# A change to a kernel

A Trainium2 kernel in Tile for eight cores. Each change is traced through the code before it is run; then its result is given, and at the end why.

## The inputs

From the reference program:

~~~python
kernel_name = 'mk_prb_d1_jaxref_r4_321df6'
_drawn_inputs = setup_float32
def setup_float32(seed: int=0):
    np.random.seed(seed)
    _w = jnp.asarray
    def _L0_attn_setup():
        import jax, jax.numpy as jnp
        import numpy as np
        NUM_HEADS = 16
        ROPE_BASE = 10000.0
        def _rotate_half(x):
            half = x.shape[-1] // 2
            x1, x2 = (x[..., :half], x[..., half:])
            return jnp.concatenate((-x2, x1), axis=-1)
        def _rope_cos_sin(seq_len, dim, dtype):
            inv_freq = 1.0 / ROPE_BASE ** (jnp.arange(0, dim, 2, dtype=jnp.float32) / dim)
            t = jnp.arange(seq_len, dtype=jnp.float32)
            freqs = jnp.einsum('i,j->ij', t, inv_freq)
            emb = jnp.concatenate((freqs, freqs), axis=-1)
            return (emb.astype(dtype), None)
        key = jax.random.key(0)
        k1, k2, k3 = jax.random.split(key, 3)
        B, S, D = (4, 256, 512)
        return {'hidden_states': jax.random.normal(k1, (B, S, D), dtype=jnp.float32), 'w_qkv': jax.random.normal(k2, (3 * D, D), dtype=jnp.float32) * 0.02, 'b_qkv': jax.random.normal(k3, (3 * D,), dtype=jnp.float32) * 0.02}
    _L0_attn_in = _L0_attn_setup()
    def _L0_ffn_setup():
        import jax, jax.numpy as jnp
        import numpy as np
        GROUP_SIZE = 64
        def ternary_quant(w_fp32, g=GROUP_SIZE):
            w = w_fp32.astype(jnp.bfloat16)
            w_g = w.reshape(-1, g)
            scale = jnp.clip(jnp.mean(jnp.abs(w_g), axis=-1, keepdims=True), 1e-08, None)
            q = jnp.clip(jnp.round(w_g / scale), -1, 1)
            w_hat = (q * scale).reshape(w.shape)
            return w + jax.lax.stop_gradient(w_hat - w)
        def rms_norm(x):
            eps = jnp.finfo(x.dtype).eps.astype(jnp.float32)
            xf = x.astype(jnp.float32)
            inv = jax.lax.rsqrt(jnp.mean(xf * xf, axis=-1, keepdims=True) + eps)
            return (xf * inv).astype(x.dtype)
        key = jax.random.key(0)
        k1, k2, k3 = jax.random.split(key, 3)
        B, S, D = (2, 512, 512)
        H = 4 * D
        x = jax.random.normal(k1, (B, S, D), dtype=jnp.float32).astype(jnp.bfloat16)
        w_gate_up = jax.random.normal(k2, (2 * H, D), dtype=jnp.float32) * 0.02
        w_proj = jax.random.normal(k3, (D, H), dtype=jnp.float32) * 0.02
        return {'x': x, 'w_gate_up': w_gate_up, 'w_proj': w_proj}
    _L0_ffn_in = _L0_ffn_setup()
    _d = {'L0_attn_hidden_states': _L0_attn_in['hidden_states'], 'L0_attn_w_qkv': _L0_attn_in['w_qkv'], 'L0_attn_b_qkv': _L0_attn_in['b_qkv'], 'L0_ffn_w_gate_up': _L0_ffn_in['w_gate_up'], 'L0_ffn_w_proj': _L0_ffn_in['w_proj']}
    _x0 = _d['L0_attn_hidden_states']
    _d['L0_attn_hidden_states'] = jax.random.normal(jax.random.fold_in(jax.random.key(0), 1), (1, 4096, 512), dtype=_x0.dtype)
    del _x0
    return _d
def setup_float32(seed=0):
    import zlib
    import numpy as np
    out = dict(_drawn_inputs(seed))
    spreads = {}
    factors = {'L0_attn_w_qkv': 2.983, 'L0_attn_b_qkv': 3.284}
    for name, (base, spread) in spreads.items():
        noise = np.random.default_rng([zlib.crc32(name.encode()), seed]).standard_normal(out[name].shape)
        drawn = base * np.exp(spread * noise) if base else spread * noise
        out[name] = jnp.asarray(drawn.astype(out[name].dtype))
    for name, factor in factors.items():
        out[name] = (out[name] * factor).astype(out[name].dtype)
    return out
def setup_inputs():
    return {k: jnp.asarray(v).astype(jnp.bfloat16) for k, v in setup_float32(0).items()}
~~~

## The kernel

This version passes the check below. Parts that the changes do not touch are left out, as marked.

~~~python
import math
import numpy as np
import concourse.bass as bass
from concourse import mybir
F32 = mybir.dt.float32
BF = mybir.dt.bfloat16
I32 = mybir.dt.int32
ALU = mybir.AluOpType
ACT = mybir.ActivationFunctionType
AX = mybir.AxisListType
ENG = mybir.EngineType
GROUPS = [list(range(8))]
EIGHT = ("core_a", "core_b", "hbm")
S, D, HD = 4096, 512, 32
SCALE = 1.0 / math.sqrt(HD)
TOP = 86.0
PAIR_LIMIT = (TOP / SCALE) ** 2 * 0.97
VS = 2.0 ** -20
L_LOW, L_HIGH, L_FLOOR = VS * math.exp(-50.0), VS * math.exp(TOP - 0.5), 1e-32
# ... lines 20 to 29 left out
def rope_tables():
    inv = 1.0 / 10000.0 ** (np.arange(0, HD, 2, dtype=np.float32) / HD)
    ang = np.arange(S, dtype=np.float32)[None, :] * inv.astype(np.float32)[:, None]
# ... lines 33 to 36 left out
def kernel(tc, ins, outs):
# ... lines 38 to 40 left out
    wqkv, bqkv = ins["L0_attn_w_qkv"], ins["L0_attn_b_qkv"]
    wgu_in, wp_in = ins["L0_ffn_w_gate_up"], ins["L0_ffn_w_proj"]
# ... lines 43 to 46 left out
    id_d = nc.inline_tensor(np.eye(128).astype(ml_dtypes.bfloat16), name="ident")
    bones_d = nc.inline_tensor(np.kron(np.eye(4), np.ones((32, 1))).astype(ml_dtypes.bfloat16), name="bones")
    PSUM = bass.MemoryType.PSUM
    with (
        tc.tile_pool(name="const", bufs=1) as cp,
        tc.tile_pool(name="work", bufs=2) as wk,
        tc.tile_pool(name="pp", bufs=6) as ppool,
        tc.tile_pool(name="psS", bufs=3, space=PSUM) as psS,
        tc.tile_pool(name="psV", bufs=1, space=PSUM) as psV,
        tc.tile_pool(name="psF", bufs=1, space=PSUM) as psF,
        tc.tile_pool(name="scratch", bufs=1, space=bass.MemoryType.DRAM) as dp,
    ):
        xT = [cp.tile([128, 8, 4, 128], BF, name=f"xT{i}") for i in range(4)]
        orecv = [xT[s // 2][:, 4 * (s % 2):4 * (s % 2) + 4].rearrange("p r k t -> p (r k t)").rearrange("p (r f) -> p r f", r=8)
                 for s in range(8)]
        wgu = cp.tile([128, 4, 8, 4, 128], BF, name="wgu")
        wp = cp.tile([128, 8, 2, 512], BF, name="wp")
        frecv = [cp.tile([128, 8, 64], BF, name=f"frecv{i}") for i in range(4)]
        fsend = [cp.tile([128, 8, 64], BF, name=f"fsend{i}") for i in range(4)]
        QK = cp.tile([128, S], BF, name="QK")
        KQ = cp.tile([128, S], BF, name="KQ")
        V = cp.tile([128, 32, 2, 33], BF, name="V")
        hT = cp.tile([128, 16, 512], BF, name="hT")
        xn, gu_raw, gu_q, guT = (hT[:, 4 * a:4 * a + 4, :] for a in range(4))
        mine = cp.tile([128, 4, 4, 128], BF, name="mine")
        xt = cp.tile([128, 4, 512], BF, name="xt")
        attn = cp.tile([128, 8, 256], BF, name="attn")
        qk_d = dp.tile([128, S], BF, name="qk_d")
        wp_raw = cp.tile([128, 4, 256], BF, name="wp_raw")
        wp_q = cp.tile([128, 4, 256], BF, name="wp_q")
        wpT = cp.tile([128, 2, 512], BF, name="wpT")
        ident = cp.tile([128, 128], BF, name="ident")
        bones = cp.tile([128, 4], BF, name="bones")
        wq_raw = cp.tile([128, 512], BF, name="wq_raw")
        wv_raw = cp.tile([64, 512], BF, name="wv_raw")
        wA = cp.tile([128, 4, 128], BF, name="wA")
        wV = cp.tile([128, 4, 64], BF, name="wV")
        bqk = cp.tile([128, 1], BF, name="bqk")
        bcol = cp.tile([128, 1], F32, name="bcol")
        bv = cp.tile([128, 64], BF, name="bv")
        bvs = cp.tile([128, 64], F32, name="bvs")
        mhalf = cp.tile([128, 4], F32, name="mhalf")
        cmask = cp.tile([128, 2, 128], F32, name="cmask")
        onesrow = cp.tile([1, 128], BF, name="onesrow")
        ones32 = cp.tile([128, 128], F32, name="ones32")
# ... lines 92 to 98 stand in the diff
        cnt = cp.tile([128, 1], I32, name="cnt")
        order = tc.manual_schedule()
# ... lines 101 to 134 stand in the diff
        nc.vector.memset(run[:], 0.0)
        nc.vector.memset(gfin[:], 1.0)
        coll = tc.collective(
            replica_groups=GROUPS, sems=21,
            shared_outs=[*(t[:] for t in xT), wgu[:], wp[:], *(t[:] for t in frecv)])
        with coll as cc:
            def gather(sem, dst, src, dst_tile):
                inc = cc.remote_dma_broadcast_einops(dst, src, remote_sem=cc.sems[sem], repeat="R p f -> S p R f")
                cc.wait_inc(cc.sems[sem], inc, acquire=[dst_tile])
            tq = psS.tile([128, 4, 128], BF, name="tq", tag="S")
            for kd in range(4):
                nc.tensor.transpose(tq[:, kd, :], wq_raw[:, 128 * kd:128 * kd + 128], ident[:])
            tv = psS.tile([128, 4, 64], BF, name="tv", tag="S")
            for kd in range(4):
                nc.tensor.transpose(tv[:, kd, :], wv_raw[:, 128 * kd:128 * kd + 128], ident[0:64, 0:64])
            nc.scalar.copy(wA[:], tq[:])
            nc.scalar.activation(wV[:], tv[:], ACT.Copy, scale=VS)
            mvs = []
            def ln_stats(i):
                st = wk.tile([128, 6], F32, name="st")
                mv = wk.tile([128, 2], F32, name="mv", bufs=4)
                nc.vector.bn_stats(st[:], xt[:, i, :])
                nc.vector.bn_aggr(mv[:], st[:])
                nc.vector.tensor_scalar(mv[:, 1:2], mv[:, 1:2], LN_EPS, None, op0=ALU.add)
                nc.gpsimd.tensor_tensor(rstd[:, i:i + 1], mv[:, 1:2], mhalf[:, 0:1], op=ALU.pow)
                mvs.append(mv)
            def ln_apply(i):
                nc.vector.tensor_scalar(xn[:, i, :], xt[:, i, :], mvs[i][:, 0:1], rstd[:, i:i + 1],
                                        op0=ALU.subtract, op1=ALU.mult)
                tp = psS.tile([128, 4, 128], BF, name="tp", tag="S")
                for kd in range(4):
                    nc.tensor.transpose(tp[:, kd, :], xn[:, i, 128 * kd:128 * kd + 128], ident[:])
                nc.scalar.copy(mine[:, i, :, :], tp[:])
            def send_x(i):
                gather(i, xT[i][:].rearrange("p r k t -> p r (k t)"), mine[:, i, :, :].rearrange("p k t -> p (k t)"), xT[i][:])
            quant = {}
            def quant_a(key, raw, qt, n):
                g = n // 64
                src = raw.rearrange("p (g e) -> p g e", e=64)
                sc = cp.tile([128, g], F32, name=f"sc{key}")
                scb = cp.tile([128, g], BF, name=f"scb{key}")
                inv = cp.tile([128, g], F32, name=f"inv{key}")
                nc.vector.tensor_reduce(sc[:], src, axis=AX.X, op=ALU.add, apply_absolute_value=True)
                nc.vector.tensor_scalar(scb[:], sc[:], 1.0 / 64, 1e-8, op0=ALU.mult, op1=ALU.max)
                nc.vector.reciprocal(inv[:], scb[:])
                q = qt.rearrange("p (g e) -> p g e", e=64)
                nc.gpsimd.tensor_tensor(q, src, inv[:].unsqueeze(2).to_broadcast([128, g, 64]), op=ALU.mult)
                quant[key] = (qt, q, scb, g)
            def quant_b(key):
                qt, q, scb, g = quant[key]
                nc.vector.tensor_scalar(qt, qt, MAGIC, MAGIC, op0=ALU.add, op1=ALU.subtract)
                nc.vector.tensor_scalar(qt, qt, 1.0, -1.0, op0=ALU.min, op1=ALU.max)
                nc.gpsimd.tensor_tensor(q, q, scb[:].unsqueeze(2).to_broadcast([128, g, 64]), op=ALU.mult)
            def gu_send(m):
                tw = psF.tile([128, 4, 128], BF, name="tw", tag="F")
                for kd in range(4):
                    nc.tensor.transpose(tw[:, kd, :], gu_q[:, m, 128 * kd:128 * kd + 128], ident[:])
                dst = guT[:, m, :].rearrange("p (k t) -> p k t", k=4)
                nc.scalar.copy(dst, tw[:])
                gather(4 + m, wgu[:, m].rearrange("p r k t -> p r (k t)"), guT[:, m, :], wgu[:, m])
            def wp_send():
                for hb in range(2):
                    tw = psF.tile([128, 4, 128], BF, name="tw", tag="F")
                    for m in range(4):
# ... lines 199 to 237 stand in the diff
                    for kd in range(4):
                        nc.tensor.matmul(ps[:, r, :], xT[i][:, r, kd, :], wV[:, kd, :], start=kd == 0, stop=kd == 3)
# ... lines 240 to 277 stand in the diff
                ps = psF.tile([128, 512], F32, name="ps", tag="F")
                for kd in range(4):
                    nc.tensor.matmul(ps[:], wgu[:, m, r, kd, :], mine[:, :, kd, :], start=kd == 0, stop=kd == 3)
                gc = wk.tile([128, 512], F32, name="gc")
                nc.vector.tensor_copy(gc[:], ps[:])
                gates_m1[k] = gc
            def ffn_act(k):
                gc = gates_m1[k]
                th = wk.tile([128, 512], F32, name="th")
                nc.scalar.activation(th[:], gc[:], ACT.Tanh, scale=0.5)
                m1 = wk.tile([128, 512], F32, name="m1")
                nc.vector.scalar_tensor_tensor(m1[:], th[:], 1.0, gc[:], op0=ALU.add, op1=ALU.mult)
                gates_m1[k] = m1
            def ffn_up(k):
                m, r = k // 4, k % 4
                hi = 4 * r + m
                ps = psF.tile([128, 512], F32, name="ps", tag="F")
                for kd in range(4):
                    nc.tensor.matmul(ps[:], wgu[:, m, 4 + r, kd, :], mine[:, :, kd, :], start=kd == 0, stop=kd == 3)
                nc.vector.scalar_tensor_tensor(hT[:, hi, :], gates_m1[k][:], 0.5, ps[:], op0=ALU.mult, op1=ALU.mult)
                if k == 0:
                    nc.gpsimd.tensor_tensor(ssacc[:], hT[:, hi, :], hT[:, hi, :], op=ALU.mult)
                else:
                    hsq = wk.tile([128, 512], F32, name="hsq")
                    nc.gpsimd.tensor_tensor(hsq[:], hT[:, hi, :], hT[:, hi, :], op=ALU.mult)
                    nc.gpsimd.tensor_tensor(ssacc[:], ssacc[:], hsq[:], op=ALU.add)
            def ffn_ss():
                ps = psF.tile([128, 4], F32, name="ps", tag="F")
                for tt in range(4):
                    nc.tensor.matmul(ps[:, tt:tt + 1], ssacc[:, 128 * tt:128 * tt + 128], ones32[:, 0:1], start=True, stop=True)
                ssm = wk.tile([128, 4], F32, name="ssm")
                nc.vector.tensor_scalar(ssm[:], ps[:], 1.0 / 2048, RMS_EPS, op0=ALU.mult, op1=ALU.add)
                nc.gpsimd.tensor_tensor(rr[:], ssm[:], mhalf[:], op=ALU.pow)
            proj_ps = {}
            def ffn_proj(tt, part):
                if part == 0:
                    proj_ps[tt] = psF.tile([128, 512], F32, name="ps", tag="F")
                ps = proj_ps[tt]
                for m in range(4 * part, 4 * part + 4):
                    nc.tensor.matmul(ps[:], hT[:, m, 128 * tt:128 * tt + 128], wp[:, m // 2, m % 2, :], start=m == 0, stop=m == 15)
                if part == 3:
                    nc.vector.scalar_tensor_tensor(fsend[tt][:], ps[:].rearrange("p (s f) -> p s f", s=8), rr[:, tt:tt + 1],
                                                   xt[:, tt, :].rearrange("p (s f) -> p s f", s=8), op0=ALU.mult, op1=ALU.add)
                    inc = cc.remote_dma_broadcast_einops(frecv[tt][:], fsend[tt][:], remote_sem=cc.sems[9 + tt], rearrange="R p S f -> S p R f")
                    cc.wait_inc(cc.sems[9 + tt], inc, acquire=[frecv[tt][:]])
            units = []
            for s in range(8):
                units += [(s, "A", 4 * s), (s, "B", 4 * s + 1), (s, "C", 4 * s + 2)]
                units += [(s, "full", kb) for kb in range(4 * s)]
            n_units = len(units)
            last = {u[0]: n for n, u in enumerate(units)}
            probs = {}
            def segs(u):
                s, kind, kb = u
                if kind in ("full", "A"):
                    return [(kb, 0, 0)]
# ... lines 334 to 340 stand in the diff
                    s = u[0]
                    g = 64 * (n % 2)
                    kt, qt = (KQ, QK) if g == 0 else (QK, KQ)
                    ps = psS.tile([128, 2, 512], F32, name="sc", tag="S")
                    tiles[n] = ps
                    for h in range(2):
                        p0 = g + 32 * h
                        for kb, qb, col in segs(u):
                            w = 128 * (4 - qb)
                            nc.tensor.matmul(ps[:, h, col:col + w], kt[p0:p0 + 32, 128 * kb:128 * kb + 128],
                                             qt[p0:p0 + 32, 512 * s + 128 * qb:512 * s + 512],
                                             start=True, stop=True, tile_position=(p0, 0))
                for n in ns:
                    u = units[n]
                    ps = tiles[n]
                    if u[1] != "full":
# ... lines 357 to 369 stand in the diff
                s = u[0]
                P = probs.pop(n)
                first = s not in acc
                if first:
                    acc[s] = psV.tile([128, 4, 2, 33], F32, name="acc")
                a = acc[s]
                done = n == last[s]
                for kb, qb0, col in segs(u):
                    for h in range(2):
                        for qb in range(qb0, 4):
                            c = col + 128 * (qb - qb0)
                            nc.tensor.matmul(a[:, qb, h, :], P[:, h, c:c + 128], V[:, kb, h, :],
                                             start=first, stop=(done and h == 1 and qb == 3), skip_group_check=True)
                            first = False
                if s == 7 and u[1] == "C":
                    nc.vector.tensor_copy(lall[:, 56:64].rearrange("p (q h) -> p q h", q=4), a[:, :, :, 32])
                if done:
                    av = wk.tile([128, 4, 2, 33], F32, name="av")
                    nc.vector.tensor_copy(av[:], a[:])
                    l = av[:, :, :, 32]
                    if s < 7:
                        nc.vector.tensor_copy(lall[:, 8 * s:8 * s + 8].rearrange("p (q h) -> p q h", q=4), l)
                    rl = wk.tile([128, 4, 2, 1], F32, name="rl")
                    nc.vector.tensor_scalar(rl[:, :, :, 0], l, L_FLOOR, None, op0=ALU.max)
                    nc.vector.reciprocal(rl[:], rl[:])
                    if s == 7:
                        nc.vector.tensor_scalar(rl[:], rl[:], gfin[:], None, op0=ALU.mult)
                    nc.vector.tensor_tensor(attn[:, s, :].rearrange("p (q h d) -> p q h d", q=4, h=2), av[:, :, :, 0:32],
                                            rl[:].to_broadcast([128, 4, 2, 32]), op=ALU.mult)
            def flag():
                lm = wk.tile([128, 2], F32, name="lm")
                nc.vector.tensor_reduce(lm[:, 0:1], lall[:], axis=AX.X, op=ALU.min)
                nc.vector.tensor_reduce(lm[:, 1:2], lall[:], axis=AX.X, op=ALU.max)
                nc.vector.tensor_scalar(lm[:, 0:1], lm[:, 0:1], L_LOW, None, op0=ALU.is_lt)
                nc.vector.tensor_scalar(lm[:, 1:2], lm[:, 1:2], L_HIGH, None, op0=ALU.is_gt)
                nv = wk.tile([1, 1], F32, name="nv")
                nc.vector.tensor_scalar(nv[:], run[:], PAIR_LIMIT, None, op0=ALU.is_gt)
                ps = psF.tile([128, 1], F32, name="ps", tag="F")
# ... lines 408 to 412 left out
            def safe_path():
# ... lines 414 to 421 left out
                    nc.sync.dma_start(out=ka[:, h, :], in_=qk_d[64 + 32 * h:96 + 32 * h, :])
                kidx = mine[:].rearrange("p i k t -> p (i k t)").bitcast(F32)
                mk = xt[:].rearrange("p i c -> p (i c)").bitcast(F32)
                qidx = wk.tile([128, 4], F32, name="qidx", bufs=1)
                nc.gpsimd.iota(kidx, pattern=[[1, 1024]], base=0, channel_multiplier=0, allow_small_or_imprecise_dtypes=True)
                nc.gpsimd.iota(qidx[:], pattern=[[-1024, 4]], base=0, channel_multiplier=1, allow_small_or_imprecise_dtypes=True)
                av_ = attn[:].rearrange("p s f -> p (s f)")
                with tc.For_i(0, 32, 1) as qb:
                    for h in range(2):
                        p0 = 32 * h
                        for c in range(4):
                            ps = psS.tile([128, 2, 512], F32, name="sc", tag="S")
                            for e in range(2):
                                k0 = 1024 * c + 512 * e
                                nc.tensor.matmul(ps[:, e, :], qa[:, h, bass.ds(qb * 128, 128)], ka[:, h, k0:k0 + 512], start=True, stop=True)
                            nc.vector.tensor_scalar(mk, kidx, qidx[:, c:c + 1], -1e30, op0=ALU.is_gt, op1=ALU.mult)
                            nc.vector.scalar_tensor_tensor(sc[:, 1024 * c:1024 * c + 1024], ps[:].rearrange("p e f -> p (e f)"), SCALE,
                                                           mk, op0=ALU.mult, op1=ALU.add)
                        mxr = wk.tile([128, 1], F32, name="mxr")
                        nc.vector.tensor_reduce(mxr[:], sc, axis=AX.X, op=ALU.max)
                        nc.vector.tensor_scalar(mxr[:], mxr[:], -1.0, None, op0=ALU.mult)
                        nc.scalar.activation(P, sc, ACT.Exp, bias=mxr[:])
                        for c in range(4):
                            tp = psS.tile([128, 8, 128], BF, name="tp", tag="S")
                            for e in range(8):
                                nc.tensor.transpose(tp[:, e, :], P[:, 1024 * c + 128 * e:1024 * c + 128 * e + 128], ident[:])
                            nc.vector.tensor_copy(PT[:, 8 * c:8 * c + 8, :], tp[:])
                        o = psF.tile([128, 33], F32, name="o", tag="F")
                        for k in range(32):
                            nc.tensor.matmul(o[:], PT[:, k, :], V[:, k, h, :], start=k == 0, stop=k == 31)
                        rl = wk.tile([128, 1], F32, name="rlf")
                        nc.vector.reciprocal(rl[:], o[:, 32:33])
                        nc.vector.tensor_scalar(av_[:, bass.ds(qb * 64 + p0, 32)], o[:, 0:32], rl[:], None, op0=ALU.mult)
                    nc.vector.tensor_scalar(qidx[:], qidx[:], 128.0, None, op0=ALU.add)
# ... lines 456 to 462 stand in the diff
            def store(s):
                with nc.allow_non_contiguous_dma(reason="128-byte runs"):
                    for qb in range(4):
# ... lines 466 to 513 stand in the diff
            aux = {}
            seq = []
# ... lines 516 to 526 stand in the diff
                    seq.append(("v", int(tok[1]), lambda i=int(tok[1]): v_chunk(i, psF, "F")))
                elif tok == "f":
                    k = sum(1 for e in seq if e[0] == "gate")
                    seq.append(("gate", k, lambda k=k: ffn_gate(k)))
                    seq.append(("up", k, lambda k=k: ffn_up(k)))
                elif tok == "ss":
                    seq.append(("ss", 0, ffn_ss))
                else:
                    for part in range(4):
                        seq.append(("p", 0, lambda tt=int(tok[1]), part=part: ffn_proj(tt, part)))
            first_b = 1
# ... lines 538 to 553 stand in the diff
            queue = [2]
            checked = False
            sent = 0
            stored = 0
# ... lines 558 to 567 stand in the diff
                    pv(n)
                    if units[n][0] == 7 and units[n][1] == "C":
                        flag_b = max(b + 1, end_main)
                queue = ns
                if b in main:
# ... lines 573 to 579 stand in the diff
                    checked = True
                    cv = nc.values_load(cnt[0:1, 0:1], min_val=0, max_val=1000)
                    with tc.If(cv > 0):
                        safe_path()
                if checked and sent < 7:
                    finish(sent)
                    sent += 1
                    if sent - stored > 3:
                        store(stored)
                        stored += 1
            for n in queue:
                pv(n)
            while sent < 8:
                finish(sent)
                sent += 1
            while stored < 8:
                store(stored)
                stored += 1
            order.__exit__(None, None, None)
~~~

## The check

Each version is built for the chip and then run in the instruction-level simulator with its race detector on. The run must end, and the outputs must be finite and agree with the reference within bounds. A version can fail by a data race, a semaphore race, a deadlock, NaN or inf, wrong values, a read of memory that it has not written, or a refusal by the build. The simulator fills memory that was never written with NaN and refuses most reads of bytes that still belong to an earlier tile. Tile gives a tile its slot at its first write; tiles of one tag take their slots in the order in which the code first writes them, while other ready work may be reordered; a deadlock over slots is found when the kernel is built.

## Change 1, to the kernel above

~~~diff
--- before.py
+++ after.py
@@ -92,7 +92,7 @@
         ssacc = cp.tile([128, 512], F32, name="ssacc")
         rr = cp.tile([128, 4], F32, name="rr")
         rstd = cp.tile([128, 4], F32, name="rstd")
-        kp = cp.tile([1, 5, 2], F32, name="kp")
+        kp = cp.tile([1, 2], F32, name="kp")
         run = cp.tile([1, 1], F32, name="run")
         lall = cp.tile([128, 64], F32, name="lall")
         gfin = cp.tile([128, 1], F32, name="gfin")
@@ -101,34 +101,34 @@
         order.__enter__()
         pid = nc.sync.partition_id()
         nc.gpsimd.memset(mhalf[:], -0.5)
-        for i in range(4):
-            nc.sync.dma_start(out=xt[:, i, :], in_=x[0, bass.ds(pid * 128 + i * 1024, 128), :])
+        x4 = x[0].rearrange("(i t) c -> t i c", i=4)
+        nc.sync.dma_start(out=xt[:, 0, :], in_=x4[bass.ds(pid * 128, 128), 0, :])
+        nc.sync.dma_start(out=xt[:, 1:4, :], in_=x4[bass.ds(pid * 128, 128), 1:4, :])
         nc.scalar.dma_start(out=ident[:], in_=id_d[:, :])
         wsrc = wqkv[:, :].rearrange("(h t d) c -> t h d c", h=2, t=3)
-        for h in range(2):
-            for t in range(2):
-                nc.scalar.dma_start(out=wq_raw[64 * t + 32 * h:64 * t + 32 * h + 32, :], in_=wsrc[t, h])
-        for h in range(2):
-            nc.scalar.dma_start(out=wv_raw[32 * h:32 * h + 32, :], in_=wsrc[2, h])
+        for t in range(2):
+            nc.scalar.dma_start(out=wq_raw[64 * t:64 * t + 64, :], in_=wsrc[t])
+        nc.scalar.dma_start(out=wv_raw[:], in_=wsrc[2])
         cs = [None] * 8
         def load_cs(j):
-            cs[j] = wk.tile([128, 2, 512], BF, name="cs", bufs=3)
+            cs[j] = wk.tile([128, 2, 512], BF, name="cs", bufs=4)
             nc.sync.dma_start(out=cs[j][:, 0, :], in_=cos_d[:, 512 * j:512 * j + 512])
             nc.sync.dma_start(out=cs[j][:, 1, :], in_=sin_d[:, 512 * j:512 * j + 512])
         with nc.allow_non_contiguous_dma(reason="bias columns"):
+            bsrc = bqkv[:].rearrange("(h t d) -> t h d", h=2, t=3)
             for t in range(2):
-                for h in range(2):
-                    b0 = 96 * h + 32 * t
-                    nc.scalar.dma_start(out=bqk[64 * t + 32 * h:64 * t + 32 * h + 32, :], in_=bqkv[b0:b0 + 32].unsqueeze(1))
-            for h in range(2):
-                nc.scalar.dma_start(out=bv[:, 32 * h:32 * h + 32], in_=bqkv[96 * h + 64:96 * h + 96].partition_broadcast(128))
-        for m in range(4):
-            nc.sync.dma_start(out=gu_raw[:, m, :], in_=wgu_in[128 * m:128 * m + 128, :])
+                nc.gpsimd.dma_start(out=bqk[64 * t:64 * t + 64, :], in_=bsrc[t].unsqueeze(2))
+            nc.gpsimd.dma_start(out=bv[:].rearrange("p (h d) -> p h d", h=2), in_=bsrc[2].partition_broadcast(128))
+        nc.sync.dma_start(out=gu_raw[:], in_=wgu_in[:, :].rearrange("(m p) c -> p m c", p=128))
         load_cs(0)
         load_cs(1)
         nc.sync.dma_start(out=bones[:], in_=bones_d[:, :])
         nc.sync.dma_start(out=wp_raw[:], in_=wp_in[:, :].rearrange("(m p) c -> p m c", p=128))
         load_cs(2)
+        load_cs(3)
+        warm = cp.tile([1, 1], F32, name="warm")
+        nc.vector.memset(warm[:], 0.0)
+        nc.scalar.activation(warm[:], warm[:], ACT.Exp)
         nc.vector.memset(onesrow[:], 1.0)
         nc.vector.memset(ones32[:], 1.0)
         nc.vector.memset(kp[:], 0.0)
@@ -199,39 +199,50 @@
                         nc.tensor.transpose(tw[:, m, :], wp_q[:, m, 128 * hb:128 * hb + 128], ident[:])
                     nc.vector.tensor_copy(wpT[:, hb, :], tw[:].rearrange("p m t -> p (m t)"))
                 gather(8, wp[:].rearrange("p r k t -> p r (k t)"), wpT[:].rearrange("p k t -> p (k t)"), wp[:])
-            raws, qbs = {}, {}
+            raws, qbs, sqs, mxs = {}, {}, {}, {}
             def qk_mm(j, pool, tag):
                 i, r0 = j // 2, 4 * (j % 2)
                 ps = pool.tile([128, 512], F32, name="ps", tag=tag)
                 for kd in range(4):
                     nc.tensor.matmul(ps[:], wA[:, kd, :], xT[i][:, r0:r0 + 4, kd, :], start=kd == 0, stop=kd == 3)
                 qb = wk.tile([128, 512], BF, name="qb", bufs=3)
+                sq = wk.tile([128, 512], BF, name="sq")
                 if j < 2:
                     nc.scalar.activation(qb[:], ps[:], ACT.Identity, bias=bcol[:, 0:1])
+                    nc.scalar.activation(sq[:], ps[:], ACT.Square, bias=bcol[:, 0:1])
                 else:
                     nc.vector.tensor_scalar(qb[:], ps[:], bcol[:, 0:1], None, op0=ALU.add)
-                qbs[j] = qb
-            def square(j):
-                sq = wk.tile([128, 512], BF, name="sq")
-                nc.gpsimd.tensor_tensor(sq[:], qbs[j][:], qbs[j][:], op=ALU.mult)
-                raws["sq", j] = sq
-            def rope(j, pool_cos=True):
+                    nc.gpsimd.tensor_tensor(sq[:], qb[:], qb[:], op=ALU.mult)
+                qbs[j], sqs[j] = qb, sq
+            def rope(j, between=()):
+                between = list(between)
+                def fill():
+                    if between:
+                        between.pop(0)()
                 qb = qbs[j]
                 sh = wk.tile([128, 512], BF, name="sh")
                 t1 = wk.tile([128, 512], BF, name="t1")
-                raw = QK[:, 0:512] if j == 0 else wk.tile([128, 512], BF, name="raw", bufs=3)[:]
-                (nc.gpsimd if pool_cos else nc.vector).tensor_tensor(t1[:], qb[:], cs[j][:, 0, :], op=ALU.mult)
+                if j % 2 == 0:
+                    raws[j // 2] = wk.tile([128, 1024], BF, name="raw")
+                raw = raws[j // 2][:, 512 * (j % 2):512 * (j % 2) + 512]
+                nc.gpsimd.tensor_tensor(t1[:], qb[:], cs[j][:, 0, :], op=ALU.mult)
                 nc.vector.stream_shuffle(sh[:], qb[:], [(a + 16) % 32 for a in range(32)])
+                fill()
                 nc.vector.tensor_tensor(sh[:], sh[:], cs[j][:, 1, :], op=ALU.mult)
+                fill()
                 nc.vector.tensor_tensor(raw, t1[:], sh[:], op=ALU.add)
-                raws[j] = raw
-                if j + 3 < 8:
-                    load_cs(j + 3)
+                while between:
+                    fill()
+                if j + 4 < 8:
+                    load_cs(j + 4)
                 nc.sync.dma_start(out=qk_d[:, 512 * j:512 * j + 512], in_=raw)
-            def swap(j):
-                sl = slice(512 * j, 512 * j + 512)
-                nc.vector.tensor_copy(KQ[0:64, sl], QK[64:128, sl])
-                nc.vector.tensor_copy(KQ[64:128, sl], QK[0:64, sl])
+            def swap(sl, eng=None):
+                if eng is nc.scalar:
+                    nc.scalar.copy(KQ[0:64, sl], QK[64:128, sl])
+                    nc.scalar.copy(KQ[64:128, sl], QK[0:64, sl])
+                else:
+                    nc.vector.tensor_copy(KQ[0:64, sl], QK[64:128, sl])
+                    nc.vector.tensor_copy(KQ[64:128, sl], QK[0:64, sl])
             def v_chunk(i, pool, tag):
                 ps = pool.tile([128, 8, 64], F32, name="ps", tag=tag)
                 for r in range(8):
@@ -240,38 +251,54 @@
                 nc.vector.tensor_tensor(
                     V[:, 8 * i:8 * i + 8, :, 0:32], ps[:].rearrange("p r (h d) -> p r h d", h=2),
                     bvs[:].rearrange("p (h d) -> p h d", h=2).unsqueeze(1).to_broadcast([128, 8, 2, 32]), op=ALU.add)
-            rows, gates = {}, {}
+            gates = {}
             def norm1(j):
                 ps = psF.tile([4, 512], F32, name="ps", tag="F")
-                nc.tensor.matmul(ps[:], bones[:], raws["sq", j][:], start=True, stop=True)
-                mx = wk.tile([4, 4], BF, name="mx")
-                nc.vector.tensor_reduce(mx[:], ps[:].rearrange("p (b t) -> p b t", b=4), axis=AX.X, op=ALU.max)
-                rows[j] = mx
-            def norm2(j):
-                ps = psF.tile([1, 4, 4], F32, name="ps", tag="F")
-                for g in range(4):
-                    nc.tensor.matmul(ps[:, g, :], ident[0:4, g:g + 1], rows[j][:], start=True, stop=True)
-                row = wk.tile([1, 4, 4], F32, name="row")
-                nc.vector.tensor_copy(row[:], ps[:])
-                for b in range(4):
-                    nc.vector.tensor_tensor(kp[:, b + 1, :], kp[:, b, :], row[:, 2:4, b], op=ALU.max)
-                pr = wk.tile([1, 2, 4], F32, name="pr")
-                nc.vector.tensor_tensor(pr[:], row[:, 0:2, :], kp[:, 0:4, :].rearrange("p b h -> p h b"), op=ALU.mult)
+                nc.tensor.matmul(ps[:], bones[:], sqs[j][:], start=True, stop=True)
+                if j % 2 == 0:
+                    mxs[j // 2] = wk.tile([4, 2, 4], BF, name="mx")
+                nc.vector.tensor_reduce(mxs[j // 2][:, j % 2, :], ps[:].rearrange("p (b t) -> p b t", b=4), axis=AX.X, op=ALU.max)
+            def norm2_ops(i):
+                ps = psF.tile([1, 4, 8], F32, name="ps", tag="F")
+                q = wk.tile([1, 2, 8], F32, name="row")
+                k1, k2, k3, k4 = (wk.tile([1, 2, 9], F32, name=f"kp{a}") for a in range(4))
+                pr = wk.tile([1, 2, 8], F32, name="pr")
                 rm = wk.tile([1, 1], F32, name="rm")
-                nc.vector.tensor_reduce(rm[:], pr[:].rearrange("p h b -> p (h b)"), axis=AX.X, op=ALU.max)
-                nc.vector.tensor_tensor(run[:], run[:], rm[:], op=ALU.max)
                 gt = wk.tile([1, 1], BF, name="gt")
-                nc.vector.tensor_scalar(gt[:], run[:], PAIR_LIMIT, None, op0=ALU.is_le)
-                nc.vector.tensor_copy(kp[:, 0, :], kp[:, 4, :])
-                gates[j] = gt
-            def norm3(j):
+                gates[i] = gt
+                def shift(dst, src, n):
+                    def f():
+                        nc.vector.tensor_copy(dst[:, :, 0:n], src[:, :, 0:n])
+                        nc.vector.tensor_tensor(dst[:, :, n:9], src[:, :, n:9], src[:, :, 0:9 - n], op=ALU.max)
+                    return f
+                def start():
+                    for g in range(4):
+                        nc.tensor.matmul(ps[:, g, :], ident[0:4, g:g + 1], mxs[i][:].rearrange("p c b -> p (c b)"), start=True, stop=True)
+                    nc.vector.tensor_copy(k1[:, :, 1:9], ps[:, 2:4, :])
+                    nc.vector.tensor_copy(k1[:, :, 0], kp[:])
+                    nc.vector.tensor_copy(q[:], ps[:, 0:2, :])
+                def last():
+                    nc.vector.tensor_copy(kp[:], k1[:, :, 8])
+                    nc.vector.tensor_tensor(run[:], run[:], rm[:], op=ALU.max)
+                    nc.vector.tensor_scalar(gt[:], run[:], PAIR_LIMIT, None, op0=ALU.is_le)
+                def prod():
+                    nc.vector.tensor_tensor(pr[:], q[:], k1[:, :, 0:8], op=ALU.mult)
+                    nc.vector.tensor_reduce(rm[:], pr[:].rearrange("p h b -> p (h b)"), axis=AX.X, op=ALU.max)
+                return [start, shift(k2, k1, 1), shift(k3, k2, 2), shift(k4, k3, 4), shift(k1, k4, 8), prod, last]
+            def norm2(i):
+                for f in norm2_ops(i):
+                    f()
+            gbs = {}
+            def norm3(i):
                 ps = psF.tile([128, 1], F32, name="ps", tag="F")
-                nc.tensor.matmul(ps[:], onesrow[:], gates[j][:], start=True, stop=True)
-                sl = slice(512 * j, 512 * j + 512)
+                nc.tensor.matmul(ps[:], onesrow[:], gates[i][:], start=True, stop=True)
                 gb = wk.tile([128, 1], F32, name="gb")
                 nc.vector.tensor_copy(gb[:], ps[:])
-                nc.vector.tensor_scalar(QK[:, sl], raws[j], gb[:], None, op0=ALU.mult)
-                swap(j)
+                gbs[i] = gb
+            def gate_qk(i, c0, c1, eng=None):
+                sl = slice(1024 * i + c0, 1024 * i + c1)
+                nc.vector.tensor_scalar(QK[:, sl], raws[i][:, c0:c1], gbs[i][:], None, op0=ALU.mult)
+                swap(sl, eng)
             gates_m1 = {}
             def ffn_gate(k):
                 m, r = k // 4, k % 4
@@ -334,7 +361,7 @@
                 if kind == "B":
                     return [(kb, 1, 0), (kb + 2, 3, 384)]
                 return [(kb, 2, 0)]
-            def scores(ns):
+            def scores(ns, after_first=None):
                 tiles = {}
                 for n in ns:
                     u = units[n]
@@ -357,13 +384,13 @@
                         for kb, qb, col in segs(u):
                             blk = ps[:, :, col:col + 128]
                             nc.vector.scalar_tensor_tensor(blk, blk, TOP / SCALE, cmask[:], op0=ALU.min, op1=ALU.add)
-                        if u[0] == 0:
-                            rest = ps[:, :, 128:{"A": 512, "B": 384, "C": 256}[u[1]]]
-                            nc.vector.tensor_scalar(rest, rest, TOP / SCALE, None, op0=ALU.min)
                     P = ppool.tile([128, 2, 512], BF, name="P")
                     w = 256 if u[1] == "C" else 512
                     nc.scalar.activation(P[:, :, 0:w], ps[:, :, 0:w], ACT.Exp, scale=SCALE)
                     probs[n] = P
+                    if after_first is not None:
+                        after_first()
+                        after_first = None
             acc = {}
             def pv(n):
                 u = units[n]
@@ -456,7 +483,7 @@
                 nc.vector.tensor_tensor(frecv[3][:, 4:8, :], frecv[3][:, 4:8, :], attn[:, 7, :].rearrange("p (q f) -> p q f", q=4), op=ALU.add)
             def finish(s):
                 i, r0 = s // 2, 4 * (s % 2)
-                fin = wk.tile([128, 256], BF, name="fin", bufs=8)
+                fin = wk.tile([128, 256], BF, name="fin", bufs=5)
                 nc.vector.tensor_tensor(fin[:].rearrange("p (q f) -> p q f", q=4), attn[:, s, :].rearrange("p (q f) -> p q f", q=4),
                                         frecv[i][:, r0:r0 + 4, :], op=ALU.add)
                 gather(12 + 1 + s, orecv[s], fin[:], orecv[s])
@@ -466,48 +493,53 @@
                         r = 512 * s + 128 * qb
                         nc.sync.dma_start(out=out[0, r:r + 128, :].rearrange("p (r f) -> p r f", r=8),
                                           in_=orecv[s][:, :, 64 * qb:64 * qb + 64])
+            scratch = psS.tile([128, 512], F32, name="scratch", tag="S")
             ln_stats(0)
             ln_stats(1)
             ln_apply(0)
             ln_stats(2)
             ln_apply(1)
-            send_x(0)
             ln_stats(3)
             ln_apply(2)
+            send_x(0)
+            ln_apply(3)
             send_x(1)
             nc.vector.tensor_copy(bcol[:], bqk[:])
             nc.vector.tensor_scalar(bvs[:], bv[:], VS, None, op0=ALU.mult)
-            ln_apply(3)
-            for m in range(2):
+            def qa_(m):
                 quant_a(f"g{m}", gu_raw[:, m, :], gu_q[:, m, :], 512)
+            qa_(0)
             send_x(2)
+            qa_(1)
             send_x(3)
+            quant_b("g0")
+            qa_(2)
+            quant_b("g1")
+            qa_(3)
+            gu_send(0)
+            quant_b("g2")
+            gu_send(1)
+            quant_b("g3")
+            gu_send(2)
+            for _ in range(8):
+                nc.tensor.matmul(scratch[:], ident[:], mine[:, 0, :, :], start=True, stop=True)
             nc.gpsimd.memset(V[:, :, :, 32:33], VS)
             nc.gpsimd.memset(cmask[:], 0.0)
             nc.gpsimd.affine_select(out=cmask[:], in_=cmask[:], pattern=[[0, 2], [1, 128]], compare_op=ALU.is_ge,
                                     fill=-1.0e5, base=0, channel_multiplier=-1)
-            quant_b("g0")
-            quant_b("g1")
-            gu_send(0)
-            quant_a("g2", gu_raw[:, 2, :], gu_q[:, 2, :], 512)
             qk_mm(0, psS, "S")
             qk_mm(1, psS, "S")
-            rope(0, pool_cos=False)
-            swap(0)
-            square(0)
-            square(1)
+            norm1(0)
+            norm1(1)
+            rope(0)
+            rope(1, norm2_ops(0))
+            norm3(0)
+            gate_qk(0, 0, 512)
             v_chunk(0, psS, "S")
             scores([0, 1])
-            rope(1, pool_cos=False)
-            norm1(0)
-            norm1(1)
+            gate_qk(0, 512, 1024)
             scores([2])
-            norm2(0)
-            norm2(1)
-            norm3(1)
-            gu_send(1)
-            quant_b("g2")
-            quant_a("g3", gu_raw[:, 3, :], gu_q[:, 3, :], 512)
+            gu_send(3)
             pv(0)
             pv(1)
             main = {}
@@ -516,11 +548,10 @@
             def do_qk(j):
                 def f():
                     qk_mm(j, psF, "F")
-                    square(j)
                     rope(j)
                 return ("qk", j, f)
-            for tok in (["q2", "v1", "q3"] + ["f"] * 3 + ["q4", "v2"] + ["f"] * 4 + ["q5"] + ["f"] * 4 + ["q6", "v3"]
-                        + ["f"] * 3 + ["q7"] + ["f"] * 2 + ["ss"] + ["p0", "p1", "p2", "p3"]):
+            for tok in (["q2", "q3", "v1"] + ["f"] * 3 + ["q4", "q5", "v2"] + ["f"] * 7 + ["q6", "q7", "v3"] + ["f"] * 6 + ["ss"]
+                        + ["p0", "p1", "p2", "p3"]):
                 if tok[0] == "q":
                     seq.append(do_qk(int(tok[1])))
                 elif tok[0] == "v":
@@ -538,16 +569,18 @@
             for a, (kind, j, f) in enumerate(seq):
                 b = first_b + a
                 main[b] = (kind, j, f)
-                if kind == "qk":
-                    early = j <= 3
-                    for d, g in ((1 if early else 2, norm1), (2 if early else 3, norm2), (2 if early else 4, norm3)):
-                        aux.setdefault(b + d, []).append(lambda g=g, j=j: g(j))
-            aux.setdefault(2, []).append(lambda: gu_send(2))
-            aux.setdefault(2, []).append(lambda: quant_b("g3"))
-            aux.setdefault(3, []).append(lambda: gu_send(3))
-            aux.setdefault(4, []).append(lambda: quant_a("p", wp_raw[:].rearrange("p m c -> p (m c)"), wp_q[:].rearrange("p m c -> p (m c)"), 1024))
-            aux.setdefault(7, []).append(lambda: quant_b("p"))
-            aux.setdefault(11, []).append(wp_send)
+                if kind == "qk" and j % 2:
+                    i = j // 2
+                    late = 0 if j == 3 else 1
+                    aux.setdefault(b + late, []).append(lambda j=j: norm1(j - 1))
+                    aux.setdefault(b + 1 + late, []).append(lambda j=j: norm1(j))
+                    aux.setdefault(b + 2 + late, []).append(lambda i=i: norm2(i))
+                    aux.setdefault(b + (2 if j == 3 else 4), []).append(lambda i=i: norm3(i))
+                    aux.setdefault(b + (2 if j == 3 else 4), []).append(lambda i=i: gate_qk(i, 0, 512))
+                    aux.setdefault(b + (2 if j == 3 else 4), []).append(lambda i=i: gate_qk(i, 512, 1024))
+            aux.setdefault(6, []).append(lambda: quant_a("p", wp_raw[:].rearrange("p m c -> p (m c)"), wp_q[:].rearrange("p m c -> p (m c)"), 1024))
+            aux.setdefault(9, []).append(lambda: quant_b("p"))
+            aux.setdefault(12, []).append(wp_send)
             end_main = first_b + len(seq)
             pairs = [[2 * a + 1, 2 * a + 2] for a in range(1, (n_units + 1) // 2)]
             pairs = [[n for n in p if n < n_units] for p in pairs]
@@ -558,10 +591,11 @@
             pend_act = None
             flag_b = None
             for b, ns in enumerate(pairs, start=1):
-                scores(ns)
                 if pend_act is not None:
-                    ffn_act(pend_act)
+                    scores(ns, lambda k=pend_act: ffn_act(k))
                     pend_act = None
+                else:
+                    scores(ns)
                 for f in aux.get(b, []):
                     f()
                 for n in queue:
@@ -573,7 +607,7 @@
                     kind, j, f = main[b]
                     f()
                     if kind == "gate":
-                        ffn_act(j)
+                        pend_act = j
                 if flag_b == b:
                     flag()
                 if not checked and flag_b is not None and b > flag_b and b >= end_main:
~~~

### Trace

1. Hunks in order.
 - `kp` becomes [1, 2].
 - x, weight, bias and gate-up loads are merged; `cs` gets 4 slots; `warm` is new.
 - `qk_mm` makes `sq`; `rope` writes halves of a [128, 1024] `raw` and takes `between`; `swap` takes a slice.
 - `norm1`, `norm2` and `norm3` work on chunk pairs; `gate_qk` is new and writes QK and KQ.
 - `scores` gains `after_first`; the s = 0 clamp goes.
 - `fin` has 5 slots.
 - The prologue is reordered and gains `scratch` (tag S).
 - The token list changes, as do the `aux` offsets.
 - `ffn_act` is deferred through `pend_act`.

2. Loads. `x4` is "(i t) c -> t i c" with i = 4, so t = pid·128 gives row i·1024 + pid·128 + p, as the old line had it. `wsrc[t]` is [2, 32, 512] against a [64, 512] destination. In order, element (h, d) meets row 64t + 32h + d, the same row as before. Sizes agree at 32768 elements. How the builder pairs unequal shapes is not in the printed lines, and no finding rests on it. `bsrc[t].unsqueeze(2)` is [2, 32, 1] against [64, 1], on the same terms. These DMAs move bf16 to bf16, so there is no cast.

3. `cs`. Loads 0 to 3 fill four slots, and `rope(j)` issues `load_cs(j + 4)` after its multiplies by `cs[j]`. For j = 0, load 4 takes slot 0 after its readers; for j = 3, load 7 takes slot 3; for j = 4 and up nothing loads. The count closes.

4. `raw` has two slots. Pair 0 is written by `rope(0)` and `rope(1)` and read by `gate_qk(0, ...)` in the prologue. Pair 2 takes that slot at q4, and pair 3 takes pair 1's slot at q6. Each comes after the gating of its predecessor in code order, provided that gating stands where step 8 places it (b = 4, before q4 at b = 10 and q6 at b = 27). No cycle arises.

5. `norm2_ops`. `k1[:, :, 0]` takes `kp`, and `k1[:, :, 1:9]` takes the eight block maxima. Shifts of 1, 2, 4 and 8 over nine entries give a complete prefix maximum. Shift 8 writes back to `k1`, copying entries 0 to 7 and maximising entry 8 with entry 0. `pr` uses `k1[:, :, 0:8]`, which excludes the block itself, as the old `kp[:, 0:4]` did. Every byte of `k2` to `k4` is written before it is read: 0:n by the copy, n:9 by the max. The VectorE operands in `start` each have one PSUM input, which the Trainium skill allows (it limits a VectorE instruction to one tensor input from PSUM).

6. `scratch`. Eight matmuls with `start=True` write [128, 512], one bank of a tag S slot, and nothing reads it. Its first write comes after the four `tp` tiles and before `qk_mm(0)`, so the slot order follows the code. `mine[:, 0, :, :]` is written by `ln_apply(0)`. PSUM stays at 3·2 + 1 + 1 = 8 banks.

7. The s = 0 clamp. QK columns 0 to 511 now come from `gate_qk(0, 0, 512)`, after `norm3(0)`. The gate zeroes them if the bound is exceeded, so off-diagonal scores stay bounded as for later s. `scores([0, 1])` and `scores([2])` follow it. Columns 512 to 1023 are gated before the loop begins, which covers s = 1.

8. Timing of pair 1. The tokens give q2 a = 0 and q3 a = 1, and `first_b = 1`, so q2 runs at b = 1 and q3 at b = 2. In the new `aux` code the branch `j % 2` holds for j = 3, with i = 1, b = 2 and late = 0:
 - `norm1(2)` goes to aux[2].
 - `norm1(3)` goes to aux[3].
 - `norm2(1)` goes to aux[4].
 - `norm3(1)` and both `gate_qk(1, ...)` go to aux[b + 2] = aux[4].
 
 The inputs of `norm1` are ready: q2 is a main step at b = 1 and q3 at b = 2, each before its aux step.

9. Does any score read QK columns 1024 to 1535 before aux[4]? Units: s = 0 has 3 (n = 0 to 2), s = 1 has 3 + 4 = 7 (n = 3 to 9), so n = 10 is (2, "A", 8). Pairs are `[2 * a + 1, 2 * a + 2]` from a = 1, with `enumerate(pairs, start=1)`: b = 1 is [3, 4], b = 2 is [5, 6], b = 3 is [7, 8], b = 4 is [9, 10]. In each trip the loop calls `scores(ns)`, then `for f in aux.get(b, [])`, then `pv`, then `main`. At b = 4, then, `scores([9, 10])` is written before `gate_qk(1, 0, 512)`.

10. What unit 10 reads. n = 10 gives g = 0, so kt = KQ and qt = QK. `segs` gives [(8, 0, 0)], w = 512. The matmul reads `KQ[0:32, 1024:1152]` and `QK[0:32, 1024:1536]`. Who wrote them? The printed writers of QK and KQ are `gate_qk` and the `swap` it calls; the old direct write `QK[:, 0:512] if j == 0` is gone and never covered these columns. `gate_qk(0, ...)` wrote columns 0 to 1023 only. The dependency tracker works on the access history in code order, so the later write becomes a write after this read and cannot serve it. On this first pass the bytes hold no written value.

11. Could the older code have had the same order? There q2 was at b = 1 with j <= 3, so norm1 ran at aux[2], and norm2 and norm3 at aux[3], one trip ahead of b = 4. The pairing of chunks 2 and 3 moves this gate to aux[4], and the difference is real.

12. The other pairs.
 - i = 2: q5 at b = 11, gate at aux[15]. s = 4 starts at n = 36, pair [35, 36], b = 17. In time.
 - i = 3: q7 at b = 28, gate at aux[32]. s = 6 starts at n = 78, b = 38. In time.
 - s = 3 starts at n = 21, b = 10, after aux[4].
 
 Only s = 2's first unit is early.

13. `pend_act`. A gate at b sets it; trip b + 1 runs `ffn_act` inside `scores`, before main's `ffn_up`. `gates_m1[k]` is m1 by then. `first_b + len(seq)` = 59, well inside the 67 pairs. The `wk` growth is small: about 2 KiB for `cs` and 1 KiB for `raw`, less 1.5 KiB for `fin`, plus a few small tiles.

14. Weighing. The one fault that follows from printed lines on every schedule is the matmul of unit 10 at b = 4, which reads QK and KQ columns from 1024 before their first write. The simulator holds NaN there, so the NaN in the scores would be its consequence; the read itself is met first. The forecast is a failure by a read of unwritten memory.

Verdict before the run: it reads memory that it has not written, or goes out of bounds (chance of passing: 4 in 100).

### Result

The version read memory that it had not written, or went out of bounds.

~~~text
concourse.bass_interp.WorkerFailure: Worker process crashed during simulation: 1 (exit code 1), 2 (exit code 1), 3 (exit code 1), 4 (exit code 1), 5 (exit code 1), 6 (exit code 1), 7 (exit code 1), 8 (exit code 1)
Worker 1 raised RuntimeError: Attempt to read data for sbuf tensor KQ_129 (id: 21) accessed memory that's uninitialized
(The other workers' errors are in this exception's `raised`, and on stderr.)
~~~

## Trying a fix

Steps 8 to 10 found this fault. The KQ named in the message is unit 10's stationary operand, `KQ[0:32, 1024:1152]`, read by `scores([9, 10])` at b = 4 before aux[4] writes it. The repair must place norm2, norm3 and both gates of pair 1 in aux[3].

~~~diff
--- before.py
+++ after.py
@@ -575,8 +575,8 @@
                     aux.setdefault(b + late, []).append(lambda j=j: norm1(j - 1))
                     aux.setdefault(b + 1 + late, []).append(lambda j=j: norm1(j))
-                    aux.setdefault(b + 2 + late, []).append(lambda i=i: norm2(i))
-                    aux.setdefault(b + (2 if j == 3 else 4), []).append(lambda i=i: norm3(i))
-                    aux.setdefault(b + (2 if j == 3 else 4), []).append(lambda i=i: gate_qk(i, 0, 512))
-                    aux.setdefault(b + (2 if j == 3 else 4), []).append(lambda i=i: gate_qk(i, 512, 1024))
+                    aux.setdefault(b + 1 + 2 * late, []).append(lambda i=i: norm2(i))
+                    aux.setdefault(b + (1 if j == 3 else 4), []).append(lambda i=i: norm3(i))
+                    aux.setdefault(b + (1 if j == 3 else 4), []).append(lambda i=i: gate_qk(i, 0, 512))
+                    aux.setdefault(b + (1 if j == 3 else 4), []).append(lambda i=i: gate_qk(i, 512, 1024))
             aux.setdefault(6, []).append(lambda: quant_a("p", wp_raw[:].rearrange("p m c -> p (m c)"), wp_q[:].rearrange("p m c -> p (m c)"), 1024))
             aux.setdefault(9, []).append(lambda: quant_b("p"))
~~~

aux[3] then holds `norm1(3)`, `norm2(1)`, `norm3(1)` and both gates in that order. q3 ran as the main step of b = 2, so their inputs exist, and the gates precede `scores([9, 10])`. Pairs 2 and 3 keep their offsets of 3 and 4. No tile or size changes, so the space totals stand. The remaining risk is a later fault in the deferred activations or the collectives that the early crash hid; nothing printed points to one. Chance of passing: 85 in 100.

The patched version passed the check.

The run confirms that pair 1's gate in aux[3] precedes unit 10's read and that nothing hidden behind the crash fails the check; the patched version was not run on a chip. The patch cures the fault: it moves the writes of QK and KQ ahead of the read. Of the two gates only `gate_qk(1, 0, 512)` had to come before `scores([9, 10])`, and aux[3] is one place for that; `gate_qk(1, 512, 1024)` writes columns 1536 to 2047, which are first read at b = 10, so the "must" in the try is too strict. It gives up one trip of slack, since `norm1(3)`, `norm2(1)`, `norm3(1)` and both gates now share aux[3]. The later pairs keep their trips.

## Why change 1 failed

The deciding rule is that a read takes only writes earlier in code order, and that the simulator refuses most reads, a plain matmul's reads of its operands among them, when their bytes are unwritten; it comes from the code order and the message. Before the change the offsets for `early` chunks put `norm3` for chunk 2 in aux[3], one trip before these columns are read. That on a chip the matmul would consume whatever KQ and QK held there, so that the scores of unit 10, the first unit of s = 2, would be wrong, is an inference that was not run.

The trace in hindsight. Steps 8 to 10 decided it, and the run of the patched version bears them out.

Step 13's numbers stand: `seq` has 6 q, 3 v, 16 gate, 16 up, 1 ss and 16 p entries, 58 in all, so 59 is right for `first_b = 1`; `units` has 24 + 4·28 = 136 entries, and `range(1, 68)` gives 67 pairs. Step 11 has the older timing of chunk 2 right; chunk 3, with q3 then at b = 3, was gated in aux[5], which its first reader at b = 10 allowed.

Three sentences are inexact without bearing on the verdict. Step 11 lays the move to aux[4] on the pairing, but the patched version keeps the pairing and gates in aux[3]: with q3 at b = 2, it is the offset of 2 that put the gate one trip too late. Step 1 says that `norm1` works on chunk pairs, but it still takes one chunk and fills half of a pair's `mx`. Step 5 says that the VectorE operands in `start` each have one PSUM input, but the copy from `kp` has none; the limit of one is kept.

The pairing of unequal load shapes in step 2 is settled for the simulator by the patched version, which passed with those loads untouched.

To carry over. When producers in a software-pipelined loop are regrouped or moved between trips, recompute for each consumer the trip at which the last write of the bytes it reads is issued, and compare it with the consumer's trip and with the order of consumer and producer inside that trip.
